# Loading of the four lookup tables: column pieces paced against the row gathers

A Trainium2 kernel in raw Bass, reviewed for correctness before it was run.

## The reference

~~~python
import numpy as np
import jax
import jax.numpy as jnp
def _softmax(x, axis=-1):
    return jax.nn.softmax(x, axis=axis)
def _gelu(x):
    return jax.nn.gelu(x, approximate=True)
def _silu(x):
    return jax.nn.silu(x)
def _sigmoid(x):
    return jax.nn.sigmoid(x)
def _layernorm(x, axis=-1, eps=1e-05):
    m = jnp.mean(x, axis=axis, keepdims=True)
    v = jnp.var(x, axis=axis, keepdims=True)
    return (x - m) / jnp.sqrt(v + eps)
def _scatter_add(tgt, idx, src, axis=0):
    return tgt.at[idx].add(src)
def _segment_sum(src, seg, n):
    return jax.ops.segment_sum(src, seg, n)
kernel_name = 'mk_rec_standalone_d1_rec_r8_0dc4d7'
def setup_inputs(seed: int=0):
    np.random.seed(seed)
    _w = jnp.asarray
    def _rec_inputs():
        import jax
        import jax.numpy as jnp
        _rk = jax.random.key(seed)
        r_x_idx = jnp.stack([jax.random.randint(jax.random.fold_in(jax.random.fold_in(_rk, 1), 0), (2048,), 86, 99990, jnp.int32), jax.random.randint(jax.random.fold_in(jax.random.fold_in(_rk, 1), 1), (2048,), 10, 99946, jnp.int32), jax.random.randint(jax.random.fold_in(jax.random.fold_in(_rk, 1), 2), (2048,), 78, 99986, jnp.int32), jax.random.randint(jax.random.fold_in(jax.random.fold_in(_rk, 1), 3), (2048,), 62, 99977, jnp.int32), jax.random.randint(jax.random.fold_in(jax.random.fold_in(_rk, 1), 4), (2048,), 1, 99988, jnp.int32), jax.random.randint(jax.random.fold_in(jax.random.fold_in(_rk, 1), 5), (2048,), 1, 99988, jnp.int32), jax.random.randint(jax.random.fold_in(jax.random.fold_in(_rk, 1), 6), (2048,), 18, 99973, jnp.int32), jax.random.randint(jax.random.fold_in(jax.random.fold_in(_rk, 1), 7), (2048,), 17, 99988, jnp.int32), jax.random.randint(jax.random.fold_in(jax.random.fold_in(_rk, 1), 8), (2048,), 44, 99975, jnp.int32), jax.random.randint(jax.random.fold_in(jax.random.fold_in(_rk, 1), 9), (2048,), 28, 99998, jnp.int32), jax.random.randint(jax.random.fold_in(jax.random.fold_in(_rk, 1), 10), (2048,), 5, 99993, jnp.int32), jax.random.randint(jax.random.fold_in(jax.random.fold_in(_rk, 1), 11), (2048,), 32, 99985, jnp.int32), jax.random.randint(jax.random.fold_in(jax.random.fold_in(_rk, 1), 12), (2048,), 51, 99951, jnp.int32), jax.random.randint(jax.random.fold_in(jax.random.fold_in(_rk, 1), 13), (2048,), 129, 99982, jnp.int32), jax.random.randint(jax.random.fold_in(jax.random.fold_in(_rk, 1), 14), (2048,), 3, 99966, jnp.int32), jax.random.randint(jax.random.fold_in(jax.random.fold_in(_rk, 1), 15), (2048,), 15, 99987, jnp.int32), jax.random.randint(jax.random.fold_in(jax.random.fold_in(_rk, 1), 16), (2048,), 22, 99998, jnp.int32), jax.random.randint(jax.random.fold_in(jax.random.fold_in(_rk, 1), 17), (2048,), 31, 99949, jnp.int32), jax.random.randint(jax.random.fold_in(jax.random.fold_in(_rk, 1), 18), (2048,), 15, 99996, jnp.int32), jax.random.randint(jax.random.fold_in(jax.random.fold_in(_rk, 1), 19), (2048,), 6, 99942, jnp.int32), jax.random.randint(jax.random.fold_in(jax.random.fold_in(_rk, 1), 20), (2048,), 28, 99986, jnp.int32), jax.random.randint(jax.random.fold_in(jax.random.fold_in(_rk, 1), 21), (2048,), 10, 99991, jnp.int32), jax.random.randint(jax.random.fold_in(jax.random.fold_in(_rk, 1), 22), (2048,), 7, 99965, jnp.int32), jax.random.randint(jax.random.fold_in(jax.random.fold_in(_rk, 1), 23), (2048,), 15, 99963, jnp.int32), jax.random.randint(jax.random.fold_in(jax.random.fold_in(_rk, 1), 24), (2048,), 29, 99990, jnp.int32), jax.random.randint(jax.random.fold_in(jax.random.fold_in(_rk, 1), 25), (2048,), 42, 99986, jnp.int32)], axis=1)
        return r_x_idx
    r_x_idx = _rec_inputs()
    def _L0_rec_setup():
        import jax, jax.numpy as jnp
        import numpy as np
        N = 512
        F = 26
        V = 12500
        D = 16
        H = 400
        K = 128
        key = jax.random.key(seed)
        ks = jax.random.split(key, 16)
        s = 0.05
        return {'x_idx': jax.random.randint(ks[0], (N, F), 0, V, dtype=jnp.int32), 'embed_table': jax.random.normal(ks[1], (F, V, D), dtype=jnp.float32) * 0.01, 'w1_table': jax.random.normal(ks[2], (F, V), dtype=jnp.float32) * 0.01, 'w1_bias': jnp.zeros((1,), dtype=jnp.float32), 'mlp_w1': jax.random.normal(ks[3], (F * D, H), dtype=jnp.float32) * s, 'mlp_b1': jnp.zeros((H,), dtype=jnp.float32), 'mlp_w2': jax.random.normal(ks[4], (H, H), dtype=jnp.float32) * s, 'mlp_b2': jnp.zeros((H,), dtype=jnp.float32), 'mlp_w3': jax.random.normal(ks[5], (H, 1), dtype=jnp.float32) * s, 'mlp_b3': jnp.zeros((1,), dtype=jnp.float32), 'cin_w0': jax.random.normal(ks[6], (K, F, F), dtype=jnp.float32) * s, 'cin_w1': jax.random.normal(ks[7], (K, K, F), dtype=jnp.float32) * s, 'cin_w2': jax.random.normal(ks[8], (K, K, F), dtype=jnp.float32) * s, 'lin_w': jax.random.normal(ks[9], (3 * K, 1), dtype=jnp.float32) * s, 'lin_b': jnp.zeros((1,), dtype=jnp.float32)}
    _L0_rec_all = _L0_rec_setup()
    _L0_rec_in = {k: v for k, v in _L0_rec_all.items() if k in ('embed_table', 'w1_table', 'w1_bias', 'mlp_w1', 'mlp_b1', 'mlp_w2', 'mlp_b2', 'mlp_w3', 'mlp_b3', 'cin_w0', 'cin_w1', 'cin_w2', 'lin_w', 'lin_b')}
    del _L0_rec_all
    return {'r_x_idx': r_x_idx, 'L0_rec_embed_table': _L0_rec_in['embed_table'], 'L0_rec_w1_table': _L0_rec_in['w1_table'], 'L0_rec_w1_bias': _L0_rec_in['w1_bias'], 'L0_rec_mlp_w1': _L0_rec_in['mlp_w1'], 'L0_rec_mlp_b1': _L0_rec_in['mlp_b1'], 'L0_rec_mlp_w2': _L0_rec_in['mlp_w2'], 'L0_rec_mlp_b2': _L0_rec_in['mlp_b2'], 'L0_rec_mlp_w3': _L0_rec_in['mlp_w3'], 'L0_rec_mlp_b3': _L0_rec_in['mlp_b3'], 'L0_rec_cin_w0': _L0_rec_in['cin_w0'], 'L0_rec_cin_w1': _L0_rec_in['cin_w1'], 'L0_rec_cin_w2': _L0_rec_in['cin_w2'], 'L0_rec_lin_w': _L0_rec_in['lin_w'], 'L0_rec_lin_b': _L0_rec_in['lin_b']}
def reference(r_x_idx, L0_rec_embed_table, L0_rec_w1_table, L0_rec_w1_bias, L0_rec_mlp_w1, L0_rec_mlp_b1, L0_rec_mlp_w2, L0_rec_mlp_b2, L0_rec_mlp_w3, L0_rec_mlp_b3, L0_rec_cin_w0, L0_rec_cin_w1, L0_rec_cin_w2, L0_rec_lin_w, L0_rec_lin_b):
    import jax
    import jax.numpy as jnp
    def _L0_rec_ref(x_idx, embed_table, w1_table, w1_bias, mlp_w1, mlp_b1, mlp_w2, mlp_b2, mlp_w3, mlp_b3, cin_w0, cin_w1, cin_w2, lin_w, lin_b):
        import jax, jax.numpy as jnp
        import numpy as np
        N = 512
        F = 26
        V = 12500
        D = 16
        H = 400
        K = 128
        n = x_idx.shape[0]
        f_ix = jnp.arange(F)
        emb = embed_table[f_ix, x_idx]
        lin1 = w1_table[f_ix, x_idx].sum(axis=1, keepdims=True) + w1_bias
        s = emb.sum(axis=1)
        fm = 0.5 * ((s * s).sum(-1) - (emb * emb).sum(axis=(1, 2)))[:, None]
        h = emb.reshape(n, F * D)
        h = jax.nn.relu(h @ mlp_w1 + mlp_b1)
        h = jax.nn.relu(h @ mlp_w2 + mlp_b2)
        mlp_out = h @ mlp_w3 + mlp_b3
        deepfm_result = lin1 + fm + mlp_out
        x0 = emb.transpose(0, 2, 1)
        last = x0
        feats = []
        for W in (cin_w0, cin_w1, cin_w2):
            last = jnp.einsum('ndl,ndf,klf->ndk', last, x0, W)
            feats.append(last)
        cin_out = jnp.concatenate(feats, axis=-1).sum(axis=1)
        cin_result = cin_out @ lin_w + lin_b
        return deepfm_result + cin_result
    y = _L0_rec_ref(r_x_idx, L0_rec_embed_table, L0_rec_w1_table, L0_rec_w1_bias, L0_rec_mlp_w1, L0_rec_mlp_b1, L0_rec_mlp_w2, L0_rec_mlp_b2, L0_rec_mlp_w3, L0_rec_mlp_b3, L0_rec_cin_w0, L0_rec_cin_w1, L0_rec_cin_w2, L0_rec_lin_w, L0_rec_lin_b)
    return y
_drawn_inputs = setup_inputs
def setup_inputs(seed=0):
    import zlib
    import numpy as np
    out = dict(_drawn_inputs(seed))
    spreads = {'L0_rec_mlp_b1': (0.0, 0.1), 'L0_rec_mlp_b2': (0.0, 0.1)}
    factors = {'L0_rec_cin_w0': 8.0, 'L0_rec_cin_w1': 8.0, 'L0_rec_cin_w2': 64.0, 'L0_rec_lin_w': 5.769}
    for name, (base, spread) in spreads.items():
        noise = np.random.default_rng([zlib.crc32(name.encode()), seed]).standard_normal(out[name].shape)
        drawn = base * np.exp(spread * noise) if base else spread * noise
        out[name] = jnp.asarray(drawn.astype(out[name].dtype))
    for name, factor in factors.items():
        out[name] = (out[name] * factor).astype(out[name].dtype)
    return out
~~~

## The kernel before

This version passed the check below.

Parts that the change does not touch are left out, as marked.

~~~python
from contextlib import ExitStack
import numpy as np
import concourse.bass as bass
from concourse import mybir
F32 = mybir.dt.float32
F32R = mybir.dt.float32r
F16 = mybir.dt.float16
I32 = mybir.dt.int32
ALU = mybir.AluOpType
ACT = mybir.ActivationFunctionType
AX = mybir.AxisListType
P = 128
BANK = 512
QUAD = BANK // P
GROUPS = (9, 9, 8)
LOOKS = 4
FIRST_LOOK = 3
LEAD = 2
EARLY = 18
PER_UNIT = 2
COLS = 98
WIDE = 26
SHARES = 4
def look_tables():
    rows = np.arange(P)[:, None] + P * np.arange(SHARES)[None, :]
    return rows.astype(np.float32), np.broadcast_to(np.arange(WIDE, dtype=np.float32), (P, WIDE))
def pair_tables(f_all, one, low, lin_row):
    first = [sum(GROUPS[:g]) for g in range(3)]
    within = [(first[g] + i, first[g] + j) for g in range(3) for i in range(GROUPS[g]) for j in range(i, GROUPS[g])]
    cross = [(first[g] + i, first[h] + j) for g, h in ((0, 1), (0, 2), (1, 2))
             for i in range(GROUPS[g]) for j in range(GROUPS[h])]
    nw = len(within)
    place = {p: n for n, p in enumerate(within)}
    columns = within + [None, cross[-1]] + cross[:-1] + [(x,) for x in range(f_all)]
    pick = np.zeros((P, 2, len(columns)), np.float32)
    for e in range(2):
        for c, pair in enumerate(columns):
            if pair is None:
                pick[one, e, c] = 1.0
            else:
                for x in pair:
                    pick[f_all * e + x, e, c] = 1.0
                    pick[low + f_all * e + x, e, c] = 1.0
    to_sq = np.zeros((P, 3, P), np.float32)
    for g in range(3):
        for i in range(GROUPS[g]):
            for j in range(GROUPS[g]):
                a, b = sorted((first[g] + i, first[g] + j))
                row = i * GROUPS[g] + j
                if a == b:
                    to_sq[row, g, place[a, a]] = 1.0
                else:
                    to_sq[row, g, place[a, b]] = 0.5
                    to_sq[row, g, place[a, a]] = -0.5
                    to_sq[row, g, place[b, b]] = -0.5
    cross_sq = np.zeros((P, 2, P), np.float32)
    for n, (a, b) in enumerate(cross):
        for x in (a, b):
            cross_sq[n % P, n // P, place[x, x]] = -0.5
    cross_sq[(len(cross) - 1) % P, 1, P - 1] = 0.5
    put = np.zeros((P, lin_row + f_all), np.float32)
    for x in range(f_all):
        put[x, lin_row + x] = 1.0
    fm = np.zeros((P, 5), np.float32)
    for g in range(3):
        n = GROUPS[g]
        fm[0:n * n, g] = 0.5 * (1.0 - np.eye(n)).reshape(-1)
    fm[:, 3] = 1.0
    fm[0:len(cross) - P, 4] = 1.0
    flat = [np.eye(P, dtype=np.float32), to_sq, cross_sq, put, fm, *look_tables()]
    return pick.reshape(P, -1), np.concatenate([x.reshape(P, -1) for x in flat], axis=1)
def deepfm_cin_kernel(nc, x_idx, rows, w1_bias, mlp_w1, mlp_b1, mlp_w2, mlp_b2, mlp_w3, mlp_b3,
                      cin_w0, cin_w1, cin_w2, lin_w, lin_b, out):
    N, F = x_idx.shape
    R = rows.shape[1]
    D = R - 1
    V = rows.shape[0] // F
    K = cin_w0.shape[0]
    H = mlp_w1.shape[1]
    T = N // P
    HALF = F // 2
    N1, N2, N3 = GROUPS
    F2, F3 = N1, N1 + N2
    NW = sum(n * (n + 1) // 2 for n in GROUPS)
    ROW1 = NW
    NROW = NW + 1
    ORD = [N1 * N1, N2 * N2, N3 * N3]
    X12, X13, X23 = N1 * N2, N1 * N3, N2 * N3
    NX_ = X12 + X13 + X23
    WO = [0, ORD[0], ORD[0] + ORD[1]]
    XO = sum(ORD)
    LINO = XO + NX_
    NCOL = LINO + F
    NC = 3
    LIN = 96
    CK = [P, P, LIN + F]
    NQ = 4
    NU = NQ * NC
    NX = 2
    NPROD = NX + NU
    RING = 3
    C8 = D // 2
    XR = 2 * F
    ONE = XR
    LO = 64
    XK = LO + XR
    HR = H - 3 * P
    REST = LO + HR + 1
    HALF_P = P // 2
    LAST = V - COLS * (P - 1)
    YCOL = BANK - T
    assert COLS * P >= V > COLS * (P - 1) and WIDE * SHARES >= COLS and WIDE * R <= YCOL and K * F <= 2 * COLS * R
    assert K == P and XR < LO and NROW < P and NX_ - P - 1 == LIN and D == 16 and N % P == 0 and F == sum(GROUPS) and X12 <= P
    with ExitStack() as ctx:
        def sb(name, shape, dt=F32):
            return ctx.enter_context(nc.sbuf_tensor(name, shape, dt))
        def psum(name):
            return ctx.enter_context(nc.psum_tensor(name, [P, BANK], F32))
        def sem(name):
            return ctx.enter_context(nc.semaphore(name))
        BLOCKS = (("y12", 0, 0, WO[1], True, N2, N1, N2),
                  ("y12", 0, X12, XO + X12 + X13, True, N2, N1, N3),
                  ("y12", 1, X12 + X13, XO + X12, False, N1, N2, N3),
                  ("y13", 0, 0, WO[2], True, N3, N1, N3),
                  ("y13", 2, X13, XO, False, N1, N3, N2),
                  ("y23", 1, 0, WO[2], True, N3, N2, N3))
        pick_np, tables_np = pair_tables(F, ONE, LO, LIN)
# ... lines 128 to 133 left out
        EMB = 3
# ... lines 135 to 162 left out
        LW = COLS * R
# ... lines 164 to 166 left out
        m1_raw = m1_space[:, 0:C8 * H].rearrange("p (c h) -> p c h", h=H)
        look_raw = [space[:, LW * i:LW * (i + 1)] for space in (w1_space, m1_space) for i in range(2)]
        look_hi = [sb(f"look_hi{i}", [P, LW], F32R) for i in range(LOOKS)]
        look_lo = [sb(f"look_lo{i}", [P, LW], F32R) for i in range(LOOKS)]
# ... lines 171 to 178 left out
        KEY_TILES = T - FIRST_LOOK
# ... lines 180 to 226 left out
        y_dram = [nc.dram_tensor(f"y{n}_scratch", (BLOCKS[n][5] * GROUPS[BLOCKS[n][1]] * BLOCKS[n][6] * BLOCKS[n][7],),
                                 F32).ap() for n in range(len(BLOCKS))]
        yl_dram = nc.dram_tensor("yl_scratch", (F, 2 * NX_), F32).ap()
        key_dram = nc.dram_tensor("key_scratch", (T * LOOKS, P), F16).ap()
# ... lines 231 to 253 left out
        m1_lo_ready, m2_lo_ready, bias_ready = sem("m1_lo_ready"), sem("m2_lo_ready"), sem("bias_ready")
        look_zeroed, look_in, look_step = sem("look_zeroed"), [sem(f"look_in{i}") for i in range(LOOKS)], sem("look_step")
        look_hi_ready, look_lo_ready = sem("look_hi_ready"), sem("look_lo_ready")
        keys_out, keys_copied, keys_stored = sem("keys_out"), sem("keys_copied"), sem("keys_stored")
        keys_in = [sem(f"keys_in{b}") for b in range(2)]
        one_hot_ready, rows_out = sem("one_hot_ready"), sem("rows_out")
        look_masked, looked = sem("look_masked"), sem("looked")
        gathered = [sem(f"gathered{t}") for t in range(T)]
        gathered_late = sem("gathered_late")
        by_pos_ready = sem("by_pos_ready")
        filled = sem("filled")
        hi_ready = sem("hi_ready")
        lo_ready = sem("lo_ready")
        x_two_ready = sem("x_two_ready")
        x32_ready = sem("x32_ready")
        quad_done, q_bank_free = sem("quad_done"), sem("q_bank_free")
        third_done, prod_ready, y_done = sem("third_done"), sem("prod_ready"), sem("y_done")
        tri_prod, tri_added, prod_added, folds = sem("tri_prod"), sem("tri_added"), sem("prod_added"), sem("folds")
        h1_zeroed = sem("h1_zeroed")
        h1_done, h1_ready, h1t_done = sem("h1_done"), sem("h1_ready"), sem("h1t_done")
        h1t_hi_ready, h1t_lo_ready = sem("h1t_hi_ready"), sem("h1t_lo_ready")
        h2_done, mlp_done, row_sums = sem("h2_done"), sem("mlp_done"), sem("row_sums")
        partial_ready, y_ready, out_stored = sem("partial_ready"), sem("y_ready"), sem("out_stored")
        def by_row_ps(n):
            return (ps_mlp, ps_y)[n // 4][:, n % 4 * P:(n % 4 + 1) * P]
        def x_no(t, h):
            return NPROD * t + h
        def s_no(t, u):
            return NPROD * t + NX + u
        def looks(t):
            return LOOKS if FIRST_LOOK <= t < T else 0
        def look_no(t, i):
            return LOOKS * (t - FIRST_LOOK) + i
        def looked_by(t):
            if looks(t + LEAD):
                return look_no(t + LEAD, 1)
            return 0 if t + LEAD < FIRST_LOOK else look_no(T - 1, LOOKS)
        LOOK_SPLIT = {3: 0, 5: 1, 7: 2, 9: 3}
        ROWS = {0: 0, 3: 1, 6: 2, 9: 3}
        KEYS = {4: 1, 6: 2, 9: 3}
        PICKED = {3: 0, 6: 1, 9: 2}
        CONSTS = 15
        WARM, WARM_FIRST, WARM_LAST = 8, 4, (4, 4)
        MOVES = [3 + 2, 2 + 2, 1 + 2]
        block = ctx.enter_context(nc.Block())
        def leave(eng, n):
            name, g, c0, col, ab, n_b, n_c, n_d = BLOCKS[n]
            n_a, here = GROUPS[g], {"y12": y12, "y13": y13, "y23": y23}[name]
            run = n_c * n_d
            order = [[run, n_a], [n_a * run, n_b]] if ab else [[run, n_b * n_a]]
            eng.dma_start(bass.AP(y_dram[n].tensor, y_dram[n].offset, order + [[1, run]]),
                          here[:, c0:c0 + run]).then_inc(y_stored[n], 16)
        def move(eng, n):
            name, g, c0, col, ab, n_b, n_c, n_d = BLOCKS[n]
            n_a = GROUPS[g]
            eng.wait_ge(y_stored[n], 16)
            eng.dma_start(moved[0:n_a * n_c, g, col:col + n_b * n_d].rearrange("p (b d) -> p b d", d=n_d),
                          bass.AP(y_dram[n].tensor, y_dram[n].offset,
                                  [[n_d, n_a * n_c], [n_a * n_c * n_d, n_b], [1, n_d]])).then_inc(moved_in[g], 16)
        def move_lin(eng, g, col, n, row, offset, st_a):
            n_a = GROUPS[g]
            eng.dma_start(moved[0:n_a * n_a, g, LINO + col:LINO + col + n],
                          bass.AP(yl_dram.tensor, yl_dram.offset + row * 2 * NX_ + offset,
                                  [[st_a, n_a], [2 * NX_, n_a], [1, n]])).then_inc(moved_in[g], 16)
        @block.sync
        def _(sp):
            by_tile = x_idx.rearrange("(p t) f -> p t f", t=T)
            sp.dma_start(idx_raw[:, 0:1, :], by_tile[:, 0:1, :]).then_inc(idx0_in, 16)
            sp.dma_start(idx_raw[:, 1:T, :], by_tile[:, 1:T, :]).then_inc(idx_in, 16)
            for h in range(2):
                ls = slice(HALF_P * h, HALF_P * (h + 1))
                sp.dma_start(w2[0:HALF_P, ls], cin_w2[0:HALF_P, ls]).then_inc(w2_in[h], 16)
            sp.wait_ge(w2_in[0], 16 * 2)
            for h in range(2):
                ls = slice(HALF_P * h, HALF_P * (h + 1))
                sp.dma_start(w1[0:HALF_P, ls], cin_w1[0:HALF_P, ls]).then_inc(w1_in[h], 16)
                if h == 0:
                    sp.wait_ge(m1_zeroed, 1)
                    sp.dma_start(m1_raw[0:XR, :, :], mlp_w1.rearrange("(c k) h -> k c h", k=XR)).then_inc(m1_in, 16)
                    sp.dma_start(m1_raw[ONE:ONE + 1, C8 - 2, :], mlp_b1.rearrange("(o h) -> o h", o=1)).then_inc(m1_in, 16)
            sp.dma_start(w0, cin_w0).then_inc(w0_in, 16)
            sp.dma_start(tables[:], tables_dram).then_inc(tables_in, 16)
            sp.dma_start(pick[:].rearrange("p e c -> p (e c)").bitcast(F32), pick_dram).then_inc(pick_in, 16)
            for n, copies in enumerate((1, 1, 1, 2, 2, 3)):
                sp.wait_ge(y_copied, copies)
                leave(sp, n)
            sp.wait_ge(moved_zeroed, 1)
            move(sp, 0)
            move(sp, 1)
            sp.wait_ge(y_stored[6], 16)
            move_lin(sp, 0, F2, N2, 0, 0, N2)
            move_lin(sp, 0, F3, N3, 0, X12, N3)
            move(sp, 2)
            move(sp, 4)
            W = 2 * NX_
            sp.dma_start(t_moved[:, 0, :], bass.AP(yl_dram.tensor, yl_dram.offset + F2 * W + X12,
                                                   [[N3, N1], [W, N2], [1, N3]])).then_inc(t_in, 16)
            sp.dma_start(t_moved[:, 1, :], bass.AP(yl_dram.tensor, yl_dram.offset + X12 + X13,
                                                   [[W, N1], [N3, N2], [1, N3]])).then_inc(t_in, 16)
            sp.wait_ge(keys_copied, 1)
            sp.dma_start(key_dram, key_t[:]).then_inc(keys_stored, 16)
            for g in range(3):
                sp.wait_ge(moved_in[g], 16 * MOVES[g])
            sp.wait_ge(look_zeroed, 1)
            for i in range(LOOKS):
                if i == 2:
                    sp.wait_ge(m2_zeroed, 1)
                    sp.dma_start(m2_raw[:, 0:3, :], mlp_w2[0:3 * P, :].rearrange("(c k) h -> k c h", k=P)).then_inc(m2_in, 16)
                    for r in (0, 32, LO):
                        sp.dma_start(m2_raw[r:r + HR, 3, :], mlp_w2[3 * P:H, :]).then_inc(m2_in, 16)
                    for r in (32, LO):
                        sp.dma_start(m2_raw[r + HR:r + HR + 1, 3, :], mlp_b2.rearrange("(o h) -> o h", o=1)).then_inc(m2_in, 16)
                    sp.wait_ge(look_zeroed, 2)
                    for n in range(3, 6):
                        sp.wait_ge(y_stored[n], 16)
                at = (F - LOOKS + i) * V
                for r, r_end in ((0, 112), (112, P - 1)):
                    sp.dma_start(look_raw[i][r:r_end, :], rows[at + r * COLS:at + r_end * COLS, :].rearrange(
                        "(p c) r -> p (c r)", c=COLS)).then_inc(look_in[i], 16)
                sp.dma_start(look_raw[i][P - 1:P, 0:LAST * R], rows[at + (P - 1) * COLS:at + V, :].rearrange(
                    "(p c) r -> p (c r)", c=LAST)).then_inc(look_in[i], 16)
            sp.wait_ge(keys_stored, 16)
            sp.wait_ge(look_lo_ready, 2)
            for n, (a, b) in enumerate(((FIRST_LOOK, FIRST_LOOK + 2), (FIRST_LOOK + 2, T))):
                sp.dma_start(key_row[:, a - FIRST_LOOK:b - FIRST_LOOK].rearrange("p t i n -> p (t i n)"),
                             key_dram[LOOKS * a:LOOKS * b, :].rearrange("r n -> (r n)").partition_broadcast(P)
                             ).then_inc(keys_in[n], 16)
            sp.wait_ge(y_ready, 1)
            sp.dma_start(out.rearrange("(p t) o -> p (t o)", t=T), y[:]).then_inc(out_stored, 16)
            sp.wait_ge(out_stored, 16)
        @block.gpsimd
        def _(pool):
            pool.iota(row_base[:], pattern=[[V, F]], base=0, channel_multiplier=0).then_inc(base_ready, 1)
            for t in range(T):
                if t < 2:
                    pool.wait_ge(ix_ready, t + 1)
                if t >= EMB:
                    pool.wait_ge(by_pos_ready, 2 * (t - EMB + 1))
                    pool.wait_ge(row_sums, t - EMB + 1)
                for f in range(F - looks(t)):
                    if t >= EMB and f and f % PER_UNIT == 0:
                        pool.wait_ge(hi_ready, s_no(t - EMB, NC + f // PER_UNIT - 1) + 1)
                    pool.indirect_dma_start(emb[t % EMB][:, f, :], None, rows,
                                            bass.IndirectOffsetOnAxis(row_ix[:, t, f:f + 1], 0)
                                            ).then_inc(gathered[t] if t < T - 1 or f < EARLY else gathered_late, 16)
        def within(mat, g, width):
            n, s = GROUPS[g], sum(GROUPS[:g])
            base = mat
            return bass.AP(base.tensor, base.offset + s * width + s, [list(base.ap)[0], [width, n], [1, n]])
        def across(mat, g, h, width, swapped=False):
            n, m = GROUPS[g], GROUPS[h]
            s, r = sum(GROUPS[:g]), sum(GROUPS[:h])
            off, st = (r * width + s, [[1, n], [width, m]]) if swapped else (s * width + r, [[width, n], [1, m]])
            return bass.AP(mat.tensor, mat.offset + off, [list(mat.ap)[0]] + st)
        ACROSS = ((0, 1, 0, X12), (0, 2, X12, X13), (1, 2, X12 + X13, X23))
        @block.scalar
        def _(act):
            for c in (2, 1, 0):
                act.dma_start(lin[:, c:c + 1], lin_w[c * K:(c + 1) * K, :]).then_inc(lin_in, 16)
            act.wait_ge(idx0_in, 16)
            for h in range(2):
                ls = slice(HALF_P * h, HALF_P * (h + 1))
                act.dma_start(w2[HALF_P:P, ls], cin_w2[HALF_P:P, ls]).then_inc(w2_in[h], 16)
            act.wait_ge(w2_in[0], 16 * 2)
            for h in range(2):
                ls = slice(HALF_P * h, HALF_P * (h + 1))
                act.dma_start(w1[HALF_P:P, ls], cin_w1[HALF_P:P, ls]).then_inc(w1_in[h], 16)
            act.wait_ge(lin_in, 16 * 3)
            act.activation(m_lin2[:, F:F + 1], lin[:, 1:2], ACT.Copy).then_inc(m_copied, 1)
            act.wait_ge(m_done, 1)
            act.activation(m_lin2[:, 0:F], ps_y[:, 0:F], ACT.Copy).then_inc(m_copied, 1)
            act.dma_start(w3_all[:], mlp_w3.rearrange("h o -> (o h)").partition_broadcast(P)).then_inc(small_in, 16)
            for c, v in enumerate((w1_bias, mlp_b3, lin_b)):
                act.dma_start(bias3[:, c:c + 1], v.partition_broadcast(P)).then_inc(small_in, 16)
            act.wait_ge(m1_in, 16 * 2)
            act.activation(m1_hi[0:LO], m1_raw[0:LO], ACT.Copy).then_inc(m1_hi_ready, 1)
            act.activation(m1_hi[LO:XK], m1_raw[0:XR], ACT.Copy).then_inc(m1_hi_ready, 1)
            act.wait_ge(w0_in, 16)
            for g in range(3):
                act.activation(ap_[:, WO[g]:WO[g] + ORD[g]].rearrange("p (i j) -> p i j", j=GROUPS[g]),
                               within(w0, g, F), ACT.Copy).then_inc(ap_ready, 1)
            def sum_first(t):
                act.activation(first_all[:], emb[t % EMB][:, :, D], ACT.Copy,
                               accum_out=first[:, t:t + 1]).then_inc(row_sums, 1)
            def copy_last_early():
                act.wait_ge(gathered[T - 1], 16 * EARLY)
                act.wait_ge(looked, look_no(T - 1, LOOKS))
                for fs in (slice(0, EARLY), slice(F - LOOKS, F)):
                    act.activation(by_pos[:, :, fs], emb[(T - 1) % EMB][:, fs, 0:D].rearrange("p f d -> p d f"), ACT.Copy)
            def copy_last_late():
                fs = slice(EARLY, F - LOOKS)
                act.wait_ge(gathered_late, 16 * (F - LOOKS - EARLY))
                act.activation(by_pos[:, :, fs], emb[(T - 1) % EMB][:, fs, 0:D].rearrange("p f d -> p d f"),
                               ACT.Copy).then_inc(by_pos_ready, 2)
            def copy_by_position(t):
                act.wait_ge(gathered[t], 16 * (F - looks(t)))
                if looks(t):
                    act.wait_ge(looked, look_no(t, LOOKS))
                act.activation(by_pos[:], emb[t % EMB][:, :, 0:D].rearrange("p f d -> p d f"),
                               ACT.Copy).then_inc(by_pos_ready, 2)
            def x_high(t, h):
                act.wait_ge(filled, x_no(t, h) + 1)
                ps = ps_s[x_no(t, h) % RING][0:XR, :].rearrange("p (c n) -> p c n", c=4)
                act.activation(xt[t % 2][0:XR, 4 * h:4 * h + 4, :], ps, ACT.Copy).then_inc(hi_ready, 1)
            def x_pairs(t):
                act.activation(x_two[0:XR], xt[t % 2][0:XR, 0:C8:2, :].bitcast(F32), ACT.Copy)
                act.activation(x_two[LO:XK], xt[t % 2][0:XR, 1:C8:2, :].bitcast(F32), ACT.Copy).then_inc(x_two_ready, 1)
            def x_full(t, h):
                act.wait_ge(lo_ready, x_no(t, h) + 1)
                act.activation(x32[t % 2][LO * h:LO * h + XR],
                               ps_s[x_no(t, h) % RING][0:XR, :].rearrange("p (c n) -> p c n", c=4),
                               ACT.Copy).then_inc(x32_ready, 1)
            def square(t, u):
                q, c = divmod(u, NC)
                ps, k = ps_s[s_no(t, u) % RING], (P, P, LIN)[c]
                act.wait_ge(filled, s_no(t, u) + 1)
                act.activation(z_hi[0:k, c, :], ps[0:k, :], ACT.Square)
                if c == 2:
                    act.activation(z_hi[LIN:LIN + F, c, :], ps[LIN:LIN + F, :], ACT.Copy)
                if c == 0 and not (t == T - 1 and u == 0):
                    if NQ * t + q >= 2:
                        act.wait_ge(prod_ready, NQ * t + q - 1)
                    act.activation(left[0:k, q % 2, :], ps[0:k, :], ACT.Square)
                act.activation(ps[0:k, :], ps[0:k, :], ACT.Square).then_inc(hi_ready, 1)
            def hidden1(t):
                act.wait_ge(h1_done, t + 1)
                if t == 0:
                    act.wait_ge(const_ready, CONSTS)
                act.activation(h1[:, 0:H], ps_mlp[:, 0:H], ACT.Relu)
                act.activation(h1[:, 3 * P + 32:3 * P + 96 - 32 + HR].rearrange("p (a b) -> p a b", b=HR)[:, 0:3:2, :],
                               ps_mlp[:, 3 * P:H].unsqueeze(1).to_broadcast([P, 2, HR]),
                               ACT.Relu).then_inc(h1_ready, 1)
            def hidden1_high(t):
                act.wait_ge(h1t_done, t + 1)
                act.activation(h1t_rest[:], ps_mlp[0:REST, 3 * P:BANK], ACT.Copy)
                act.activation(h1t_hi[:], ps_mlp[:, 0:3 * P].rearrange("p (c n) -> p c n", c=3),
                               ACT.Copy).then_inc(h1t_hi_ready, 1)
            def look_high(i):
                act.wait_ge(look_in[i], 48)
                act.activation(look_hi[i][:], look_raw[i][:], ACT.Copy).then_inc(look_hi_ready, 1)
            def second_high():
                act.wait_ge(m2_in, 16 * 6)
                act.activation(m2_hi[:], m2_raw[:, 0:3, :], ACT.Copy).then_inc(m2_hi_ready, 1)
                act.activation(m2_rest[:], m2_raw[0:REST, 3, :], ACT.Copy).then_inc(m2_hi_ready, 1)
            def tile(t):
                for u in range(NC, NU):
                    if u == NU - 2 and t + 1 < T - 1:
                        copy_by_position(t + 1)
                    square(t, u)
                    if u == NU - 1 and t + 1 == T - 1:
                        copy_last_early()
                        copy_last_late()
                    if t == 0 and u in LOOK_SPLIT:
                        look_high(LOOK_SPLIT[u])
                    if t == 0 and u == 8:
                        second_high()
                    if u == 5:
                        hidden1(t)
                    if u == 7:
                        hidden1_high(t)
            def start_tile(t):
                x_high(t, 0)
                x_high(t, 1)
                x_full(t, 0)
                square(t, 0)
                x_full(t, 1)
                square(t, 1)
                square(t, 2)
                x_pairs(t)
                sum_first(t)
            act.wait_ge(b_done, 1)
            for h in range(2):
                act.activation(b_a[:, HALF * h:HALF * (h + 1), :],
                               ps_q[h][:, 0:HALF * (F + 1)].rearrange("p (f g) -> p f g", g=F + 1),
                               ACT.Copy).then_inc(b_copied, 1)
            act.wait_ge(b_copied, 2)
            for g in range(3):
                act.activation(bp[:, WO[g]:WO[g] + ORD[g]].rearrange("p (i j) -> p i j", j=GROUPS[g]),
                               within(b_a, g, F + 1), ACT.Copy).then_inc(bp_ready, 1)
            act.activation(bp[:, LINO:NCOL], b_a[:, :, F], ACT.Copy).then_inc(bp_ready, 1)
            act.wait_ge(y_blocks, 1)
            act.activation(y12, ps_mlp[0:X12, 0:NX_], ACT.Copy).then_inc(y_copied, 1)
            act.wait_ge(y_blocks, 2)
            act.activation(y13, ps_y[0:X13, 0:X13 + X23], ACT.Copy).then_inc(y_copied, 1)
            act.activation(y23, ps_y[0:X23, X13 + X23:X13 + 2 * X23], ACT.Copy).then_inc(y_copied, 1)
            act.wait_ge(yl_block, 1)
            act.activation(yl, ps_s[2][0:F, 0:2 * NX_], ACT.Copy).then_inc(y_copied, 1)
            act.wait_ge(y_copied, 4)
            act.dma_start(yl_dram, yl).then_inc(y_stored[6], 16)
            act.activation(t_own[:], ps_y[0:X12, BANK - N3:BANK], ACT.Copy).then_inc(t_copied, 1)
            act.wait_ge(keys_out, 1)
            act.activation(key_t[:], ps_s[0][0:T * LOOKS, 0:P], ACT.Copy).then_inc(keys_copied, 1)
            copy_by_position(0)
            act.wait_ge(moved_zeroed, 1)
            move(act, 3)
            move(act, 5)
            act.wait_ge(y_stored[6], 16)
            move_lin(act, 1, 0, N1, F2, NX_, N1)
            move_lin(act, 1, F3, N3, F2, X12 + X13, N3)
            move_lin(act, 2, 0, N1, F3, NX_ + X12, N1)
            move_lin(act, 2, F2, N2, F3, NX_ + X12 + X13, N2)
            x_high(0, 0)
            x_high(0, 1)
            x_full(0, 0)
            x_full(0, 1)
            act.wait_ge(by_row_done, 1)
            for n, k in enumerate(ORD + [F, P, NX_ - P]):
                w = NW if n == 3 else NROW
                act.activation(by_row[0:k, n, 0:w], by_row_ps(n)[0:k, 0:w], ACT.Copy).then_inc(by_row_copied, 1)
            for c, k in ((1, P), (2, LIN)):
                act.activation(zw_hi[0:k, c, 0:NROW], by_row_ps(c + 3)[0:k, 0:NROW], ACT.Copy,
                               scale=0.5).then_inc(zw_hi_ready, 1)
            act.wait_ge(t_step, 2)
            act.wait_ge(const_ready, CONSTS)
            for e in range(2):
                c = LO + F * e + F3
                act.activation(zt_hi[0:X12, e, c:c + N3], t_pad[:, LIN + F3:LIN + F], ACT.Copy,
                               scale=0.5).then_inc(zt_hi_ready, 1)
            act.wait_ge(zlin_done, 1)
            act.activation(zw_hi[LIN:LIN + F, 2, 0:NW], ps_q[0][LIN:LIN + F, 0:NW], ACT.Copy).then_inc(zw_hi_ready, 1)
            square(0, 0)
            square(0, 1)
            act.wait_ge(za_done, 1)
            act.activation(zw_hi[:, 0, 0:NROW], ps_t[:, 0:NROW], ACT.Copy).then_inc(zw_hi_ready, 1)
            square(0, 2)
            x_pairs(0)
            sum_first(0)
            for t in range(T):
                tile(t)
                if t + 1 < T:
                    start_tile(t + 1)
        @block.vector
        def _(dve):
            dve.wait_ge(base_ready, 1)
            for n, ts in enumerate((slice(0, 1), slice(1, T))):
                dve.wait_ge(idx_in if n else idx0_in, 16)
                dve.tensor_scalar(idx_wrap[:, ts], idx_raw[:, ts], 0.0, float(V), ALU.is_lt,
                                  ALU.mult).then_inc(ix_step, 1)
                dve.wait_ge(ix_step, 2 * n + 1)
                dve.scalar_tensor_tensor(idx_wrap[:, ts], idx_raw[:, ts], float(V - 1), idx_wrap[:, ts], ALU.min,
                                         ALU.add).then_inc(ix_step, 1)
                dve.wait_ge(ix_step, 2 * n + 2)
                dve.scalar_tensor_tensor(row_ix[:, ts], idx_wrap[:, ts], 0.0,
                                         row_base[:].unsqueeze(1).to_broadcast([P, ts.stop - ts.start, F]),
                                         ALU.max, ALU.add).then_inc(ix_ready, 1)
            MAGIC = 12582912.0
            look_base = row_base[:, F - LOOKS:F].unsqueeze(1).to_broadcast([P, T, LOOKS])
            dve.wait_ge(ix_ready, 2)
            dve.tensor_tensor(look_v[:], row_ix[:, :, F - LOOKS:F], look_base, ALU.subtract).then_inc(look_step, 1)
            dve.wait_ge(look_step, 1)
            dve.tensor_scalar(look_step1[:], look_v[:], 1.0 / COLS, (0.5 - COLS / 2) / COLS, ALU.mult,
                              ALU.add).then_inc(look_step, 1)
            dve.wait_ge(look_step, 2)
# ... lines 607 to 609 left out
            dve.wait_ge(look_step, 4)
            dve.scalar_tensor_tensor(look_col[:], look_row[:], -float(COLS), look_v[:], ALU.mult,
                                     ALU.add).then_inc(look_step, 1)
            dve.wait_ge(look_step, 5)
# ... lines 614 to 663 left out
            def z_low(t, u):
# ... lines 665 to 668 left out
                if t == T - 1 and u == 0:
                    dve.wait_ge(prod_ready, NQ * t - 1)
                    dve.tensor_scalar(left[0:k, 0, :], ps, 1.0, None, ALU.mult).then_inc(lo_ready, 1)
                else:
                    z.then_inc(lo_ready, 1)
            def times_left(t, q):
                dve.wait_ge(quad_done, NQ * t + q + 1)
                ps = ps_q[q % 2][0:NROW, :]
                dve.tensor_tensor(ps if q else acc[0][0:NROW, :], ps, left[0:NROW, q % 2, :],
                                  ALU.mult).then_inc(prod_ready, 1)
                if q == 0:
                    dve.nop().then_inc(q_bank_free, 1)
            def sum_of(q):
                return acc[q % 2] if q < NQ - 1 else prod_sum
            def add_product(t, q):
                dve.wait_ge(prod_ready, NQ * t + q + 1)
# ... lines 685 to 770 left out
            def look_low(i):
                dve.wait_ge(look_hi_ready, i + 1)
                dve.tensor_tensor(look_lo[i][:], look_raw[i][:], look_hi[i][:].bitcast(F32),
                                  ALU.subtract).then_inc(look_lo_ready, 1)
            def keys_to_one_hot(t, i):
# ... lines 776 to 862 left out
        def _(pe):
            pe.wait_ge(lin_in, 16 * 3)
            for h in range(2):
                ls = slice(HALF_P * h, HALF_P * (h + 1))
                pe.wait_ge(w2_in[h], 16 * 2)
                for g in range(F):
# ... lines 869 to 871 left out
            for h in range(2):
                ls = slice(HALF_P * h, HALF_P * (h + 1))
                pe.wait_ge(w1_in[h], 16 * 2)
                for f in range(F):
# ... lines 876 to 901 left out
            for g, ps in enumerate((ps_q[0], ps_q[1], ps_t)):
                ws = slice(WO[g], WO[g] + ORD[g])
                pe.matmul(ps[0:ORD[g], 0:NCOL], ap_[:, ws], bp[:], start=True, stop=False)
                mm = pe.matmul(ps[0:ORD[g], XO:LINO], bp[:, ws], ap_[:, XO:LINO], start=False, stop=True)
# ... lines 906 to 930 left out
            def main(t, u):
# ... lines 932 to 944 left out
                if c == 1:
                    if q == 0 and t:
                        pe.wait_ge(tri_added, t)
                    w = slice(LO * (1 - h), LO * (1 - h) + XK)
                    pe.matmul(ps_t[0:XK, :], zt_hi[:, e, w], lo_x, start=(q == 0), stop=False)
                    pe.matmul(ps_t[0:XK, :], zt_lo[:, e, w], hi_x, start=False, stop=False)
# ... lines 951 to 1008 left out
            def look_rows(t, i):
# ... lines 1010 to 1015 left out
                for j in range(SHARES):
                    ws = slice(j * WIDE * R, min((j + 1) * WIDE, COLS) * R)
                    o = ps_y[:, 0:ws.stop - ws.start]
                    pe.matmul(o, one_hot[n % 2][:, j, :], look_hi[i][:, ws], start=(j == 0), stop=False)
# ... lines 1020 to 1027 left out
            for n, col, k in blocks:
                if n != 3:
                    o, j = by_row_ps(n)[0:k, ROW1:NROW], n if n < 3 else n - 1
                    pe.matmul(o, ap_[:, col:col + k], lin[:, 0:1], start=(n % 4 == 0), stop=False)
                    pe.matmul(o, ident[0:k, 0:k], fm[0:k, j:j + 1], start=False, stop=False)
# ... lines 1033 to 1057 left out
            for t in range(T):
                after = t + 1 if t + 1 < T else None
                for u in range(NU):
                    more = after is not None and after < T - 1
# ... lines 1062 to 1083 left out
                elif after < T - 1:
                    hidden2(t)
                    picked(after, 1)
                    picked(after, 2)
                else:
                    hidden2(t)
                    free = ring_bank(s_no(after, 0))
# ... lines 1091 to 1098 left out
def kernel(**inputs):
# ... lines 1100 to 1106 left out
    arrays = {"x_idx": np.ascontiguousarray(inputs["r_x_idx"]),
              "rows": np.concatenate([emb.reshape(fields * vocab, dim), first.reshape(fields * vocab, 1)], axis=1)}
    for name in ("w1_bias", "mlp_w1", "mlp_b1", "mlp_w2", "mlp_b2", "mlp_w3", "mlp_b3",
                 "cin_w0", "cin_w1", "cin_w2", "lin_w", "lin_b"):
# ... lines 1111 to 1113 left out
    args = [nc.dram_tensor(k, a.shape, mybir.dt.from_np(a.dtype), kind="ExternalInput").ap() for k, a in arrays.items()]
    out = nc.dram_tensor("out", (arrays["x_idx"].shape[0], 1), F32, kind="ExternalOutput").ap()
# ... lines 1116 to 1118 left out
~~~

## The change

The four whole-table loads used for the one-hot lookups are long transfers that share the DMA engines with the indirect row gathers. Each table load is cut into `PIECES = 3` column pieces. Before each piece the sync queue waits until a given number of gathers of tile 1 or tile 2 has completed, moving on by `PACE = 2` gathers per piece. The gathers then keep their share of the DMA engines, while the tables still arrive in time for `look_high`.

~~~diff
--- before.py
+++ after.py
@@ -13,8 +13,10 @@
 BANK = 512
 QUAD = BANK // P
 GROUPS = (9, 9, 8)
 LOOKS = 4
+PIECES = 3
+PACE = 2
 FIRST_LOOK = 3
 LEAD = 2
 EARLY = 18
 PER_UNIT = 2
@@ -366,11 +368,16 @@
                     sp.wait_ge(look_zeroed, 2)
                     for n in range(3, 6):
                         sp.wait_ge(y_stored[n], 16)
                 at = (F - LOOKS + i) * V
-                for r, r_end in ((0, 112), (112, P - 1)):
-                    sp.dma_start(look_raw[i][r:r_end, :], rows[at + r * COLS:at + r_end * COLS, :].rearrange(
-                        "(p c) r -> p (c r)", c=COLS)).then_inc(look_in[i], 16)
+                for n in range(PIECES):
+                    behind = PIECES * i + n
+                    t = 1 if behind < PIECES * 2 else 2
+                    sp.wait_ge(gathered[t], 16 * (PACE * (behind - (t - 1) * PIECES * 2) + 11 * (2 - t) + 1))
+                    cs = slice(COLS * n // PIECES * R, COLS * (n + 1) // PIECES * R)
+                    for r, r_end in ((0, 112), (112, P - 1)):
+                        sp.dma_start(look_raw[i][r:r_end, cs], rows[at + r * COLS:at + r_end * COLS, :].rearrange(
+                            "(p c) r -> p (c r)", c=COLS)[:, cs]).then_inc(look_in[i], 16)
                 sp.dma_start(look_raw[i][P - 1:P, 0:LAST * R], rows[at + (P - 1) * COLS:at + V, :].rearrange(
                     "(p c) r -> p (c r)", c=LAST)).then_inc(look_in[i], 16)
             sp.wait_ge(keys_stored, 16)
             sp.wait_ge(look_lo_ready, 2)
@@ -488,9 +495,9 @@
                 act.activation(h1t_rest[:], ps_mlp[0:REST, 3 * P:BANK], ACT.Copy)
                 act.activation(h1t_hi[:], ps_mlp[:, 0:3 * P].rearrange("p (c n) -> p c n", c=3),
                                ACT.Copy).then_inc(h1t_hi_ready, 1)
             def look_high(i):
-                act.wait_ge(look_in[i], 48)
+                act.wait_ge(look_in[i], 16 * (2 * PIECES + 1))
                 act.activation(look_hi[i][:], look_raw[i][:], ACT.Copy).then_inc(look_hi_ready, 1)
             def second_high():
                 act.wait_ge(m2_in, 16 * 6)
                 act.activation(m2_hi[:], m2_raw[:, 0:3, :], ACT.Copy).then_inc(m2_hi_ready, 1)
~~~

## The check

The check is the build for the chip, then a run in the instruction-level simulator with its race detector on. The run must end, and the outputs must be finite and agree with the reference within bounds. The ways it can end:

A. it passes
B. a data race: two accesses to the same memory (SBUF, PSUM or DRAM) that nothing orders, a PSUM bank conflict among them
C. a semaphore race: a wait that different increments can meet, or an increment or clear that is not ordered with a wait and can change what the wait sees
D. deadlock or hang: instructions wait on each other for ever, whether the build finds the cycle, the simulator stops, or the run times out
E. NaN or inf turns up in an output or on the way
F. wrong values: finite, but they differ from the reference by more than the check allows
G. a read of memory that was never written or still holds another tile's data, or an access out of bounds
H. the build refuses the kernel: no space, an operand or instruction that the hardware rules do not allow, or a check of the builder such as low-precision accumulation
I. the chip stops the program with an error

## The review, before the run

**Pacing waits on `gathered[t]`.** This is the only new synchronisation. The new line is `sp.wait_ge(gathered[t], 16 * (PACE * (behind - (t - 1) * PIECES * 2) + 11 * (2 - t) + 1))`.
- `behind` runs from 0 to 11.
- For 0..5, `t = 1` and the waits are for 12, 14, 16, 18, 20 and 22 gathers, that is 192 to 352.
- For 6..11, `t = 2` and the waits are for 1, 3, 5, 7, 9 and 11 gathers, that is 16 to 176.
- `looks(1)` and `looks(2)` are 0, so each semaphore ends at 26 * 16 = 416. Every value is reachable.

Reachable does not mean well defined. For tiles 1 and 2 the Pool loop issues all 26 `indirect_dma_start` calls with no wait between them, because `t >= EMB` is false. All 26 increments of 16 therefore target one semaphore with nothing ordering their completions.

The Trainium skill's page "DMA: Bandwidth & Descriptors" says DMAs through one queue need not complete in order. It also says that when transfers in flight share a semaphore, a multiple of 16 can be reached by a mix of their partial completions. A wait for 192 out of 416 can thus be met by many different sets of increments.

No data hangs on these waits, since SP never reads `emb`. That closes the data hazard but not the semaphore one.

**How the rest of the kernel treats DMA semaphores.** Every DMA-semaphore wait shown asks for the full count:
- `lin_in` 16 * 3, `m1_in` 16 * 2, `m2_in` 16 * 6, each `w1_in[h]` and `w2_in[h]` 16 * 2, and `moved_in[g]` 5, 4 and 3.
- Where a prefix was wanted, a separate semaphore was made: `idx0_in` beside `idx_in`, `keys_in[b]`, and `gathered_late` beside `gathered[T - 1]` for the first `EARLY` gathers.

The `gathered_late` split concerns this same Pool queue, so queue order was not relied on there. The new waits are the first visible prefix waits on a semaphore with many unordered DMAs in flight.

**`look_in[i]`.** Each table now gives 3 * 2 pieces plus the last-partition load, 7 increments. `look_high` waits for `16 * (2 * PIECES + 1)` = 112, the full count. No other wait on `look_in` is visible.

**Column slices.** `COLS * n // PIECES * R` groups as ((98n)//3)*17 and gives 0, 544, 1105 and 1666. `LW` is 1666, so the pieces tile the row without gap or overlap. Source and destination use the same `cs`, and the two row ranges give 112 and 15 partitions on both sides. Safe.

**Last partition.** It holds 54 table rows, written as `0:LAST * R`, disjoint from the pieces that end at partition 127. The tail is written by the same code as before. Safe.

**Reuse of `w1_space` and `m1_space`.** The writes still come after `look_zeroed` 1, and from `i == 2` after `look_zeroed` 2 and `y_stored[3..5]`. The split keeps that order. `look_high` still reads only after every write has landed. Safe.

**Deadlock.** The gathers of tiles 1 and 2 need only `ix_ready`, which comes from the index loads at the start of the SP stream. They need neither the tables nor `hi_ready`. No cycle runs through SP. Later waits on `look_lo_ready` and `keys_stored` keep their order.

**Build and numerics.** Each piece is a plain fp32 HBM-to-SBUF copy with contiguous runs of about 2.2 KB, far below any descriptor limit. No arithmetic changes.

**Least trusted place.** The pacing wait. If the race detector treats Pool-queue DMAs as completing in issue order, or ignores waits that guard no data, the kernel passes. If it judges the semaphore itself, the first wait for 192 on `gathered[1]` is already ambiguous. Separate semaphores per paced group of gathers, each waited to its full count, would remove the doubt.

Chances: A 0.27, B 0.03, C 0.63, D 0.03, E 0.005, F 0.01, G 0.01, H 0.01, I 0.005.

Forecast: C

## The result

The version failed with a semaphore race.

~~~text
SemaphoreRace: SP (I-98) waits for semaphore $176 gathered1 >= 192, which can be met by Pool (I-240) (incremented it to 16), Pool (I-243) (incremented it to 32), Pool (I-246) (incremented it to 48), Pool (I-249) (incremented it to 64), Pool (I-252) (incremented it to 80), Pool (I-255) (incremented it to 96), Pool (I-258) (incremented it to 112), Pool (I-261) (incremented it to 128), Pool (I-264) (incremented it to 144), Pool (I-267) (incremented it to 160), Pool (I-270) (incremented it to 176), Pool (I-273) (incremented it to 192) and also by Pool (I-282) (incremented it to 240), Pool (I-285) (incremented it to 256), Pool (I-288) (incremented it to 272), Pool (I-291) (incremented it to 288), Pool (I-294) (incremented it to 304), Pool (I-297) (incremented it to 320), Pool (I-300) (incremented it to 336), Pool (I-303) (incremented it to 352), Pool (I-306) (incremented it to 368), Pool (I-309) (incremented it to 384), Pool (I-312) (incremented it to 400), Pool (I-315) (incremented it to 416): on hardware the wait may pass after either.
~~~

## The repair

A later version passed the same check. Against the failing version:

~~~diff
--- before.py
+++ after.py
@@ -10,18 +10,19 @@
 ACT = mybir.ActivationFunctionType
 AX = mybir.AxisListType
 P = 128
 BANK = 512
 QUAD = BANK // P
 GROUPS = (9, 9, 8)
 LOOKS = 4
 PIECES = 3
 PACE = 2
+PACED_FROM = 36
 FIRST_LOOK = 3
 LEAD = 2
 EARLY = 18
 PER_UNIT = 2
 COLS = 98
 WIDE = 26
 SHARES = 4
 def look_tables():
     rows = np.arange(P)[:, None] + P * np.arange(SHARES)[None, :]
@@ -255,19 +256,19 @@
         m1_hi_ready, m2_hi_ready = sem("m1_hi_ready"), sem("m2_hi_ready")
         m1_lo_ready, m2_lo_ready, bias_ready = sem("m1_lo_ready"), sem("m2_lo_ready"), sem("bias_ready")
         look_zeroed, look_in, look_step = sem("look_zeroed"), [sem(f"look_in{i}") for i in range(LOOKS)], sem("look_step")
         look_hi_ready, look_lo_ready = sem("look_hi_ready"), sem("look_lo_ready")
         keys_out, keys_copied, keys_stored = sem("keys_out"), sem("keys_copied"), sem("keys_stored")
         keys_in = [sem(f"keys_in{b}") for b in range(2)]
         one_hot_ready, rows_out = sem("one_hot_ready"), sem("rows_out")
         look_masked, looked = sem("look_masked"), sem("looked")
         gathered = [sem(f"gathered{t}") for t in range(T)]
-        gathered_late = sem("gathered_late")
+        gathered_late, issued = sem("gathered_late"), sem("issued")
         by_pos_ready = sem("by_pos_ready")
         filled = sem("filled")
         hi_ready = sem("hi_ready")
         lo_ready = sem("lo_ready")
         x_two_ready = sem("x_two_ready")
         x32_ready = sem("x32_ready")
         quad_done, q_bank_free = sem("quad_done"), sem("q_bank_free")
         third_done, prod_ready, y_done = sem("third_done"), sem("prod_ready"), sem("y_done")
         tri_prod, tri_added, prod_added, folds = sem("tri_prod"), sem("tri_added"), sem("prod_added"), sem("folds")
@@ -364,50 +365,51 @@
                     for r in (0, 32, LO):
                         sp.dma_start(m2_raw[r:r + HR, 3, :], mlp_w2[3 * P:H, :]).then_inc(m2_in, 16)
                     for r in (32, LO):
                         sp.dma_start(m2_raw[r + HR:r + HR + 1, 3, :], mlp_b2.rearrange("(o h) -> o h", o=1)).then_inc(m2_in, 16)
                     sp.wait_ge(look_zeroed, 2)
                     for n in range(3, 6):
                         sp.wait_ge(y_stored[n], 16)
                 at = (F - LOOKS + i) * V
                 for n in range(PIECES):
-                    behind = PIECES * i + n
-                    t = 1 if behind < PIECES * 2 else 2
-                    sp.wait_ge(gathered[t], 16 * (PACE * (behind - (t - 1) * PIECES * 2) + 11 * (2 - t) + 1))
+                    sp.wait_ge(issued, PIECES * i + n + 1)
                     cs = slice(COLS * n // PIECES * R, COLS * (n + 1) // PIECES * R)
                     for r, r_end in ((0, 112), (112, P - 1)):
                         sp.dma_start(look_raw[i][r:r_end, cs], rows[at + r * COLS:at + r_end * COLS, :].rearrange(
                             "(p c) r -> p (c r)", c=COLS)[:, cs]).then_inc(look_in[i], 16)
                 sp.dma_start(look_raw[i][P - 1:P, 0:LAST * R], rows[at + (P - 1) * COLS:at + V, :].rearrange(
                     "(p c) r -> p (c r)", c=LAST)).then_inc(look_in[i], 16)
             sp.wait_ge(keys_stored, 16)
             sp.wait_ge(look_lo_ready, 2)
             for n, (a, b) in enumerate(((FIRST_LOOK, FIRST_LOOK + 2), (FIRST_LOOK + 2, T))):
                 sp.dma_start(key_row[:, a - FIRST_LOOK:b - FIRST_LOOK].rearrange("p t i n -> p (t i n)"),
                              key_dram[LOOKS * a:LOOKS * b, :].rearrange("r n -> (r n)").partition_broadcast(P)
                              ).then_inc(keys_in[n], 16)
             sp.wait_ge(y_ready, 1)
             sp.dma_start(out.rearrange("(p t) o -> p (t o)", t=T), y[:]).then_inc(out_stored, 16)
             sp.wait_ge(out_stored, 16)
+        def paces(n):
+            return PACED_FROM <= n < PACED_FROM + PACE * PIECES * LOOKS and (n - PACED_FROM) % PACE == 0
         @block.gpsimd
         def _(pool):
             pool.iota(row_base[:], pattern=[[V, F]], base=0, channel_multiplier=0).then_inc(base_ready, 1)
             for t in range(T):
                 if t < 2:
                     pool.wait_ge(ix_ready, t + 1)
                 if t >= EMB:
                     pool.wait_ge(by_pos_ready, 2 * (t - EMB + 1))
                     pool.wait_ge(row_sums, t - EMB + 1)
                 for f in range(F - looks(t)):
                     if t >= EMB and f and f % PER_UNIT == 0:
                         pool.wait_ge(hi_ready, s_no(t - EMB, NC + f // PER_UNIT - 1) + 1)
                     pool.indirect_dma_start(emb[t % EMB][:, f, :], None, rows,
-                                            bass.IndirectOffsetOnAxis(row_ix[:, t, f:f + 1], 0)
+                                            bass.IndirectOffsetOnAxis(row_ix[:, t, f:f + 1], 0),
+                                            engine_sem=issued if paces(F * t + f) else None
                                             ).then_inc(gathered[t] if t < T - 1 or f < EARLY else gathered_late, 16)
         def within(mat, g, width):
             n, s = GROUPS[g], sum(GROUPS[:g])
             base = mat
             return bass.AP(base.tensor, base.offset + s * width + s, [list(base.ap)[0], [width, n], [1, n]])
         def across(mat, g, h, width, swapped=False):
             n, m = GROUPS[g], GROUPS[h]
             s, r = sum(GROUPS[:g]), sum(GROUPS[:h])
             off, st = (r * width + s, [[1, n], [width, m]]) if swapped else (s * width + r, [[width, n], [1, m]])
~~~

## Which parts matter

Each of these was run through the same check:

- only the part of the repair at lines 19 to 19 (from `FIRST_LOOK = 3`) of the failing version: failed with a semaphore race, as before
- only the part of the repair at lines 264 to 264 (from `gathered_late = sem("gathered_late")`) of the failing version: failed with a semaphore race, as before
- the repair without its part at lines 373 to 375 (from `behind = PIECES * i + n`) of the failing version: failed with a semaphore race, as before
- the repair without its part at lines 404 to 404 (from `bass.IndirectOffsetOnAxis(row_ix[:, t, f:f + 1], 0)`) of the failing version: deadlocked ("DeadlockException: Deadlock detected! / simulate(): machine quiescent with 44 timeline(s) still parked — deadlock: /   core 0 I-1510: parked on SemWait { wait: SyncWait { sync_type: semaphore, id: 159, ant_name: Some("look_in0"), wait_mode: sem_ge_imm, wait_value: Some(112), wait_reg: None }, receive_overhead_ns: 8 }")

## Why

**The fault.** The failing version paces each table piece with a wait on a DMA completion count that is still climbing:

`sp.wait_ge(gathered[t], 16 * (PACE * (behind - (t - 1) * PIECES * 2) + 11 * (2 - t) + 1))`

At `behind = 0`, `t` is 1 and the value is 16 * (0 + 11 + 1) = 192. That is the wait the tool names as `gathered1 >= 192`.

`gathered[1]` is incremented by the Pool loop, once per `indirect_dma_start` with `.then_inc(gathered[t] ..., 16)`. For `t = 1`, `looks(1)` is 0, so there are 26 gathers and the final count is 416. The message fits this: I-240 to I-315 in steps of 3 is 26 positions, and the counts run from 16 to 416. I-240 is therefore `f = 0`, I-273 is `f = 11` and I-315 is `f = 25`.

Tile 1 has no wait between its gathers, because the waits inside the loop need `t >= EMB` and `EMB` is 3. All 26 transfers can be in flight together, and nothing in the code shown orders their completions. The wait needs twelve increments. It may get those of `f = 0..11`, the first list in the message, or those of `f = 14..25`, the second list.

**What the repair does.** It adds a semaphore `issued` and passes it as `engine_sem=issued if paces(F * t + f) else None`. `paces` is true for even n from 36 to 58, twelve values: tile 1 from `f = 10` and tile 2 up to `f = 6`. The SP wait becomes `sp.wait_ge(issued, PIECES * i + n + 1)`, for 1 to 12.

Increments and waits now match exactly. Each increment is tied to one particular gather on one engine, and no longer to whichever transfers finish first. Nothing quoted in this document describes `engine_sem`. Its name, its use and the passing run indicate that the Pool engine itself counts in program order.

**Which lines decide.**
- The replaced wait (373 to 375) is necessary: the repair without it still fails with the semaphore race.
- The `engine_sem` argument (404) is necessary: the repair without it deadlocks. In SP's order the wait for `issued` comes before every load of table 0 that increments `look_in[0]`. The tool shows a wait for `look_in0` at 112 parked. 112 is 16 * 7, the count that `look_high(0)` on the scalar engine asks for. That wait stands for loads which SP does not issue, because nothing raises `issued`.
- The constant (19) alone and the declaration (264) alone change nothing; in those runs no other line uses the value or the semaphore. `paces` was not run on its own.

The piece slices and the `look_in` count of `16 * (2 * PIECES + 1)` are unchanged in the passing version, so they are not what the check rejected.

**Cure or silence.** It is a cure for the ambiguous wait, and it alters the meaning. Pieces now follow the issue of gathers, where before they followed completion, and they start at slightly different places. No data depended on either.

**Not settled.** The message names two sets of twelve out of the 26 and so skips two gathers, those at 208 and 224 (`f = 12` and `13`); nothing shown says why it picks these two sets. The other eleven pacing waits have the same form, but the tool reported only the first; that they would be flagged too is not run. Whether the new pacing is as good for speed is not shown.

## On a chip

The ambiguity is real on a chip: the Trainium skill's page "DMA: Bandwidth & Descriptors" says that transfers in flight which share a semaphore can fill a count with a mix of partial completions. The harm here would be limited to pieces starting at an unintended moment, since in the code shown SP reads nothing the gathers write, `look_high` still waits for the full `look_in` count, and `gathered[1]` and `gathered[2]` each go on to 416, above every pacing value. That rests on the skill page and the visible code; no chip run is shown.

## The review in hindsight

The review was right in both cause and letter. The deciding step was "A wait for 192 out of 416 can thus be met by many different sets of increments." It came from checking that `t >= EMB` is false for tiles 1 and 2, so that 26 gathers can be in flight on one semaphore. It did not stop at "Every value is reachable."

The comparison with the rest of the kernel carried weight too: `gathered_late` was already a separate semaphore where a prefix of the gathers on this queue was wanted. The review also kept apart two questions that are easily merged, whether data hangs on the wait and whether the wait is well defined.

Its proposed remedy, separate semaphores per paced group with full-count waits, differs from the repair that passed and was not run. No real flaw shows in the argument.

## What to carry to other kernels

When a change adds a wait on a DMA semaphore, compare the value with the total of all increments to that semaphore that may have been issued by then, those already landed included. A value below that total does not by itself say which transfers have finished, even when they come from one queue and even when the wait only sets the pace. Where data hangs on the wait, look for a semaphore that the wanted transfers have to themselves and a wait for its full count, as this kernel does with `gathered_late`. A count on the issuing engine, as in the repair, was used here for a wait that only sets the pace; it does not show that any transfer's data has landed. When a wait moves to a new semaphore, check that its increments exist and match the waits: without them this kernel deadlocked.
